# A change to a kernel

A Trainium2 kernel in raw Bass. Each change is traced through the code before it is run; then its result is given, and at the end why.

## The inputs

From the reference program:

~~~python
kernel_name = 'mk_audio_tower_d1_tok_audfeat512_r4_4b8731'
~~~

The reference program's inputs, by name, type and shape:

~~~text
x: float32 [32, 375, 128]
L0_tok_W: float32 [128, 128]
L0_tok_b: float32 [128]
L0_attn_Wu: float32 [384, 128]
L0_attn_bu: float32 [384]
L0_attn_Wv: float32 [384, 128]
L0_attn_bv: float32 [384]
L0_attn_Wo: float32 [128, 384]
L0_attn_bo: float32 [128]
L0_attn_Wp: float32 [128, 1]
L0_attn_bp: float32 [128]
L0_attn_Wl: float32 [3, 128, 128]
L0_attn_bl: float32 [3, 128]
L0_attn_Wr: float32 [384, 128]
L0_attn_br: float32 [384]
L0_ffn_Wg: float32 [128, 8]
L0_ffn_bg: float32 [8]
L0_ffn_W1: float32 [8, 128, 512]
L0_ffn_b1: float32 [8, 512]
L0_ffn_W2: float32 [8, 512, 128]
L0_ffn_b2: float32 [8, 128]
~~~

## The kernel

This version passes the check below. Parts that the changes do not touch are left out, as marked.

~~~python
from contextlib import ExitStack
import concourse.bass as bass
from concourse import mybir
F32 = mybir.dt.float32
F32R = mybir.dt.float32r
I32 = mybir.dt.int32
U32 = mybir.dt.uint32
ALU = mybir.AluOpType
ACT = mybir.ActivationFunctionType
P = 128
B, L, D = 32, 375, 128
K = 128
LO = L - K + 1
HALF = LO // 2
NB = 2
TOK = NB * LO
T = B // NB
PAIRS = T // 2
CH = 384
MC = CH // P
NE, FF = 8, 512
# ... lines 22 to 24 left out
SKEW = LO + HALF
LAGS = 512
Q = 64
# ... lines 28 to 37 stand in the diff
    o_dram = nc.dram_tensor("o_dram", [CH, B, LO], F32).ap()
    comb_dram = nc.dram_tensor("comb_dram", [2, NE * GROUPS, HALF], F32).ap()
    with ExitStack() as ctx:
        def sem(name):
            return ctx.enter_context(nc.semaphore(name))
        def in_sbuf(stack):
# ... lines 44 to 50 stand in the diff
        mean_mat = sb("mean_mat", [P, P])
        ident = sb("ident", [P, P])
        row_mean = sb("row_mean", [1, P])
# ... lines 54 to 61 stand in the diff
        idx_f = lb("idx_f", [P, LAGS])
        r_h = lb("r_h", [P, LAGS])
        r_sq = lb("r_sq", [P, LAGS])
        r_ms = lb("r_ms", [P, LAGS])
# ... lines 66 to 76 left out
        ee = [lb(f"ee{s}", [P, NB, LO - 1]) for s in range(2)]
        lag_stack.close()
        w1_hi = sb("w1_hi", [P, NE, FF], F32R)
# ... lines 80 to 86 stand in the diff
        xt = [fb(f"xt{s}", [P, NB, L]) for s in range(2)]
        tn = [fb(f"tn{s}", [P, 3, NB]) for s in range(2)]
        sc = [fb(f"sc{s}", [P, NB, L]) for s in range(2)]
        ht = [fb(f"ht{s}", [P, TOK]) for s in range(2)]
        sq1 = [fb(f"sq1{s}", [P, TOK]) for s in range(2)]
        lnv1 = [fb(f"lnv1{s}", [P, TOK]) for s in range(2)]
        y01 = [fb(f"y01{s}", [P, TOK]) for s in range(2)]
# ... lines 94 to 115 stand in the diff
        y02 = sb("y02", [P, TOK])
        ys2 = sb("ys2", [P, TOK])
# ... lines 118 to 127 left out
        es = sb("es", [HALF, GROUPS])
        pr = sb("pr", [HALF, 2, GROUPS])
        oh = sb("oh", [HALF, 2, GROUPS, NE])
# ... lines 131 to 144 stand in the diff
        z_done, tau_done, coef_steps = sem("z_done"), sem("tau_done"), sem("coef_steps")
        fold_mm, fold_hi, fold_lo = sem("fold_mm"), sem("fold_hi"), sem("fold_lo")
        lag_h, lag_sq, lag_ms, lag_rms = sem("lag_h"), sem("lag_sq"), sem("lag_ms"), sem("lag_rms")
        lag_copied, lag_staged, lag_r = sem("lag_copied"), sem("lag_staged"), sem("lag_r")
        lag_add, lag_inv, lag_g, lag_mm = sem("lag_add"), sem("lag_inv"), sem("lag_g"), sem("lag_mm")
        lag_out, lag_stored = sem("lag_out"), sem("lag_stored")
        x_in = [sem(f"x_in{s}") for s in range(2)]
        conv_steps, conv_done = sem("conv_steps"), sem("conv_done")
        h_done, xc_done, sq_done, var_done = sem("h_done"), sem("xc_done"), sem("sq_done"), sem("var_done")
        ln_done, y0_done, ys_done = sem("ln_done"), sem("y0_done"), sem("ys_done")
        nt_done, w_done, xn_done = sem("nt_done"), sem("w_done"), sem("xn_done")
        hi_done, lo_done = sem("hi_done"), sem("lo_done")
        stored1 = [sem(f"stored1{s}") for s in range(2)]
        uv_mm, uv_act = sem("uv_mm"), sem("uv_act")
        u_stored = [sem(f"u_stored{s}") for s in range(2)]
# ... lines 160 to 165 stand in the diff
        w2_hi_done, w2_lo_done = sem("w2_hi_done"), sem("w2_lo_done")
        uoh_in = [sem(f"uoh_in{s}") for s in range(2)]
        y_done, att_done, h2_done = sem("y_done"), sem("att_done"), sem("h2_done")
        xc2, sq2_done, var2, ln2, y0s, yss = (sem(n) for n in ("xc2", "sq2_done", "var2", "ln2", "y0s", "yss"))
        nt2_done, w2s, xn2_done, hi2, lo2 = (sem(n) for n in ("nt2_done", "w2s", "xn2_done", "hi2", "lo2"))
        gate_mm, gate_steps, gap_exp, comb_done, combT, cT_done = (
            sem(n) for n in ("gate_mm", "gate_steps", "gap_exp", "comb_done", "combT", "cT_done"))
        comb_stored = [sem(f"comb_stored{s}") for s in range(2)]
        cb_in = [sem(f"cb_in{s}") for s in range(2)]
        up_mm, hid_h, hid_l, down_mm = sem("up_mm"), sem("hid_h"), sem("hid_l"), sem("down_mm")
        scaled_done, added = sem("scaled_done"), sem("added")
        out_stored = [sem(f"out_stored{s}") for s in range(2)]
        H_CR, XN_CR, XC_CR, UV_CR, UM_CR, EV_CR, W_CR, DMA_CR = 4, 2, 2, 4, 14, 4, 1, 16
        def m(a, n):
            return mat_sb[:, a:a + n]
# ... lines 181 to 184 left out
        def _(sp):
            for s in range(2):
                sp.sem_inc(stored1[s], DMA_CR)
                sp.sem_inc(u_stored[s], DMA_CR)
# ... lines 189 to 194 stand in the diff
            for s in range(2):
                sp.dma_start(xt[s][:], x[:, NB * s:NB * s + NB, :]).then_inc(x_in[s], 16)
            def store_h(g):
                for s in range(2):
                    t = 2 * g + s
                    sp.wait_ge(h_done, H_CR + 2 * t + 2)
                    sp.dma_start(h_dram[bass.ds(t, 1)].rearrange("a p n -> (a p) n"), ht[s][:]).then_inc(stored1[s], 16)
            with sp.Fori(0, PAIRS - 1) as g:
                for s in range(2):
                    t = 2 * g + s
                    sp.wait_ge(conv_done, 2 * t + 2)
                    sp.dma_start(xt[s][:], x[:, bass.ds(NB * (t + 2), NB), :]).then_inc(x_in[s], 16)
                store_h(g)
            store_h(PAIRS - 1)
            sp.wait_ge(lag_out, MC)
# ... lines 210 to 235 stand in the diff
                    sp.dma_start(o_groups[bass.ds(3 * i + q, 1)].rearrange("a p q l -> (a p) q l"), ot[q][:]
                                 ).then_inc(o_stored[q], 16)
# ... lines 238 to 256 stand in the diff
                sp.wait_ge(cT_done, t + 1)
                sp.dma_start(comb_dram[s], cT[:]).then_inc(comb_stored[s], 16)
# ... lines 259 to 269 stand in the diff
                    t = 2 * i + s
                    if load:
# ... lines 272 to 283 left out
            for s in range(2):
                sp.wait_ge(out_stored[s], 16 * PAIRS)
        @block.gpsimd
        def _(pool):
            pool.sem_inc(h_done, H_CR)
            pool.memset(mean_mat[:], 1.0 / D).then_inc(consts, 1)
            pool.memset(row_mean[:], 1.0 / D).then_inc(consts, 1)
# ... lines 291 to 313 left out
            def pair(g, par, ahead=True):
                for s in range(2):
                    t = 2 * g + s
                    pool.wait_ge(y0_done, t + 1)
                    pool.tensor_tensor(sq1[s][:], y01[s][:], y01[s][:], ALU.mult).then_inc(ys_done, 1)
                if ahead:
                    scale_h(g + 1)
                for s in range(2):
                    t = 2 * g + s
                    pool.wait_ge(xn_done, XN_CR + t + 1)
                    if not isinstance(g, int) or g > 0:
                        pool.wait_ge(uv_mm, 14 * g)
# ... lines 326 to 336 left out
            pool.wait_ge(uv_act, UV_CR + 7 * T)
            for s in range(2):
                pool.wait_ge(u_stored[s], DMA_CR + 16 * PAIRS)
                pool.wait_ge(stored1[s], DMA_CR + 16 * PAIRS)
            def stage_v(i, first):
# ... lines 342 to 354 stand in the diff
                    if e == 0:
                        if not first:
                            pool.wait_ge(out_stored[s], 16 * i)
                        src = h2[s]
                    else:
                        pool.wait_ge(added, NE * t + e)
                        src = acc[s]
                    pool.tensor_tensor(acc[s][:], src[:], scaled[e % 2][:], ALU.add).then_inc(added, 1)
# ... lines 363 to 374 left out
        def _(pe):
# ... lines 376 to 379 left out
            pe.sem_inc(xc_done, XC_CR)
            pe.sem_inc(uv_mm, UM_CR)
            XC1, VAR1, UV = bank[0:2], bank[2:4], bank[4:8]
            NET = VAR1[1]
# ... lines 384 to 388 left out
            HU = UVG // 2
# ... lines 390 to 420 left out
            def project(g, par, ahead=True, net=None, last=False):
                for k in range(14):
# ... lines 423 to 435 left out
                    if c == 0:
                        pe.wait_ge(hi_done, t + 1)
                        pe.wait_ge(lo_done, t + 1)
                    pe.wait_ge(uv_act, 7 * t + c + 1)
                    ps = UV[(14 * par + k) % 4]
                    if c < MC:
                        split_product(ps[:, 0:TOK], uvg_hi[:, P * c:P * c + P], uvg_lo[:, P * c:P * c + P],
                                      hi, lo, True, True).then_inc(uv_mm, 1)
                    else:
# ... lines 445 to 448 left out
                        pe.matmul(ps[0:HALF, 0:CH], tl, uvg_hi[:, CH:2 * CH], start=False, stop=True
                                  ).then_inc(uv_mm, 1)
            net_ms(0)
            centred(0)
            variance(0, 1)
# ... lines 454 to 460 stand in the diff
            project(PAIRS - 2, 0, ahead=False)
            project(PAIRS - 1, 1, ahead=False, last=True)
            pe.wait_ge(uv_act, UV_CR + 7 * T)
            pe.wait_ge(lag_out, MC)
            def toeplitz(i):
                for r in range(GI):
                    if r == GI // 2:
# ... lines 468 to 474 stand in the diff
                        pe.wait_ge(v_staged, 3 * i + r // 4 + 1)
                    ps = bank[r % 4]
# ... lines 477 to 483 stand in the diff
            with pe.Fori(0, IT) as i:
# ... lines 485 to 497 stand in the diff
                if not (isinstance(t, int) and t < 1):
                    pe.wait_ge(xn2_done, t)
                pe.matmul(XC[:, 0:TOK], centre[:], h2[s][:], start=True, stop=True).then_inc(xc2, 1)
            def prep_var(t):
                pe.wait_ge(sq2_done, t + 1)
                pe.matmul(ATT[:, 0:TOK], mean_mat[:], sq2[:], start=True, stop=True).then_inc(var2, 1)
# ... lines 504 to 510 stand in the diff
                    ps = ATT[0:HALF, NE * q:NE * q + NE]
                    pe.matmul(ps, th, gh, start=True, stop=False)
                    pe.matmul(ps, th, gl, start=False, stop=False)
                    mm = pe.matmul(ps, tl, gh, start=False, stop=True)
                mm.then_inc(gate_mm, 1)
            def prep_turn(t):
                pe.wait_ge(comb_done, t + 1)
                pe.transpose(ATT[0:NE * GROUPS, 64:64 + HALF], comb[:].rearrange("p e g -> p (e g)"),
                             ident[0:HALF, 0:HALF]).then_inc(combT, 1)
            def down(t, k):
# ... lines 521 to 526 left out
                mm = split_product(DOWN[e % 2][:, 0:TOK], w2_hi[:, e, w], w2_lo[:, e, w],
                                   hid_hi[k % NR][:], hid_lo[k % NR][:], f == 0, f == FC - 1)
                mm.then_inc(down_mm, 1)
            def up(t, k, s):
                e, f = k // FC, k % FC
                if not (isinstance(t, int) and t == 0 and k < 4):
                    pe.wait_ge(hid_l, NE * FC * t + k - 3)
                split_product(UP[k % 4][:, 0:TOK], w1_hi[:, e, P * f:P * f + P], w1_lo[:, e, P * f:P * f + P],
# ... lines 535 to 551 stand in the diff
                        down(t, k - LAG)
                    elif not first:
                        down(t - 1, NE * FC + k - LAG)
# ... lines 555 to 563 stand in the diff
                for s in range(2):
                    tile(2 * i + s, s)
            tile(T - 2, 0)
# ... lines 567 to 570 left out
        def _(act):
            act.sem_inc(uv_act, UV_CR)
            act.sem_inc(toep_out, EV_CR)
# ... lines 574 to 576 left out
            UV, NET = bank[4:8], bank[3]
            act.activation(coef[:, 0], UV[2][:, 0:B], ACT.Sigmoid, bias=tok_bias[:], scale=0.1).then_inc(tau_done, 1)
            HU = UVG // 2
            act.wait_ge(iota_done, 3)
            act.activation(r_h[:], idx_f[:], ACT.Identity, bias=col(C_BP), scale=col(C_WP)).then_inc(lag_h, 1)
            act.wait_ge(lag_h, 1)
            act.activation(r_sq[:], r_h[:], ACT.Square).then_inc(lag_sq, 1)
# ... lines 584 to 589 stand in the diff
                act.activation(sq1[s][:], bank[s][:, 0:TOK], ACT.Square).then_inc(sq_done, 1)
            def rstd(g, rms=None):
                act.preload_act_table_set("natural_log_exp_and_others")
                for s in range(2):
# ... lines 594 to 596 left out
                    act.activation(lnv1[s][:], bank[2 + s][:, 0:TOK], ACT.Ln, bias=eps_col[:]).then_inc(ln_done, 1)
# ... lines 598 to 602 left out
            def project(g, par, ahead=True, net=None, last=False):
                for k in range(14):
                    if ahead and k in (9, 10):
                        square(g + 2, k - 9)
                    if net is not None and k == 4:
                        act.wait_ge(lag_mm, net + 1)
                        act.activation(r_h[:], NET[:, 0:LAGS], ACT.Identity, bias=b_layer[:]).then_inc(lag_h, 1)
# ... lines 610 to 619 left out
                    if c == 0:
                        act.wait_ge(u_stored[s], 16 * g + DMA_CR)
                    act.wait_ge(uv_mm, UM_CR + 7 * t + c + 1)
                    if c < MC:
# ... lines 624 to 630 stand in the diff
                        act.dma_start(u_dram[bass.ds(t, 1)].rearrange("a p m n -> (a p) m n"), ut[s][:]
                                      ).then_inc(u_stored[s], 16)
# ... lines 633 to 640 left out
                rstd(2 * j + 2)
                project(2 * j + 1, 1, net=j)
# ... lines 643 to 663 stand in the diff
                act.activation(sq2[:], XC[:, 0:TOK], ACT.Square).then_inc(sq2_done, 1)
            def prep_rstd(t):
                act.wait_ge(var2, t + 1)
                act.activation(lnv2[:], ATT[:, 0:TOK], ACT.Ln, bias=eps_col[:]).then_inc(ln2, 1)
# ... lines 668 to 673 left out
            def prep_hi(t, s):
                act.wait_ge(xn2_done, t + 1)
                if not (isinstance(t, int) and t < 2):
                    act.wait_ge(up_mm, NE * FC * (t - 1))
                act.activation(hl3[s][:, 0], xn2[:], ACT.Copy, bias=1.0).then_inc(hi2, 1)
# ... lines 679 to 694 stand in the diff
                    if not (isinstance(t, int) and t == 0 and k < NR):
                        act.wait_ge(down_mm, j - NR + 1)
                    act.activation(hid_hi[k % NR][:], bank[k % 4][:, 0:TOK], ACT.Relu).then_inc(hid_h, 1)
            act.preload_act_table_set("natural_log_exp_and_others")
# ... lines 699 to 706 stand in the diff
                    tile(2 * i + s, s, True)
            tile(T - 2, 0, True)
            tile(T - 1, 1, False)
        @block.vector
# ... lines 711 to 716 stand in the diff
            dve.wait_ge(iota_done, 2)
            dve.tensor_copy(idx_f[:], idx_i[:]).then_inc(iota_done, 1)
# ... lines 719 to 729 left out
            for j in range(1, 7):
                step(dve.scalar_tensor_tensor(den[:, j], pw[:, j], 1.0, den[:, j - 1], ALU.add, ALU.mult))
                step(dve.tensor_tensor(pw[:, j + 1], pw[:, j], pw[:, j], ALU.mult))
            step(dve.tensor_scalar(coef[:, 1], pw[:, 7], -1.0, None, ALU.mult))
# ... lines 734 to 742 stand in the diff
            def net_norm(l):
                dve.wait_ge(lag_rms, l + 1)
# ... lines 745 to 748 left out
                dve.scalar_tensor_tensor(r_g[:], r_h[:], 0.0, r_inv[:], ALU.max, ALU.mult).then_inc(lag_g, 1)
            def conv(i):
                for s in range(2):
# ... lines 752 to 754 left out
                    dve.tensor_copy(tn[s][:], coef[:, :, bass.ds(NB * t, NB)]).then_inc(conv_steps, 1)
                    for b in range(NB):
                        if b == 0:
                            dve.wait_ge(conv_steps, 5 * t + 1)
                        dve.scalar_tensor_tensor(ee[s][:, b], xt[s][:, b, 0:LO - 1], tn[s][:, 1, b:b + 1],
                                                 xt[s][:, b, K:L], ALU.mult, ALU.add).then_inc(conv_steps, 1)
                        dve.tensor_tensor_scan(sc[s][:, b, 0:K], tn[s][:, 0, b:b + 1].to_broadcast([P, K]),
                                               xt[s][:, b, 0:K], 0.0, ALU.mult, ALU.add).then_inc(conv_steps, 1)
# ... lines 763 to 767 left out
            def norm1(g, par):
# ... lines 769 to 781 left out
                for s in range(2):
                    t = 2 * g + s
                    dve.wait_ge(hi_done, t + 1)
                    dve.scalar_tensor_tensor(hl1[par][s][:, 1], xn1[s][:], 1.0, hl1[par][s][:, 0].bitcast(F32),
                                             ALU.add, ALU.subtract).then_inc(lo_done, 1)
# ... lines 787 to 790 left out
            with dve.Fori(0, 3) as j:
# ... lines 792 to 795 left out
                norm1(2 * j + 2, 0)
# ... lines 797 to 809 stand in the diff
                        dve.wait_ge(w1_hi_done, i + 1)
                        w = bass.ds(i, 1)
# ... lines 812 to 823 stand in the diff
                dve.wait_ge(uoh_in[s], 80 * (i + 1))
                if not (isinstance(t, int) and t < 2):
# ... lines 826 to 828 left out
            def prep_nt(t):
                dve.wait_ge(yss, t + 1)
                dve.scalar_tensor_tensor(nt2[:], ATT[:, 0:TOK], LN_EPS, ys2[:], ALU.add, ALU.mult).then_inc(nt2_done, 1)
            def prep_w(t):
                dve.wait_ge(nt2_done, t + 1)
                dve.scalar_tensor_tensor(nt2[:], nt2[:], -3.0, y02[:], ALU.add, ALU.mult).then_inc(w2s, 1)
            def prep_xn(t):
                dve.wait_ge(w2s, t + 1)
                if not (isinstance(t, int) and t < 1):
                    dve.wait_ge(lo2, t)
                dve.scalar_tensor_tensor(xn2[:], XC[:, 0:TOK], -0.5, nt2[:], ALU.mult, ALU.mult).then_inc(xn2_done, 1)
            def prep_lo(t, s):
                dve.wait_ge(hi2, t + 1)
                dve.scalar_tensor_tensor(hl3[s][:, 1], xn2[:], 1.0, hl3[s][:, 0].bitcast(F32), ALU.add, ALU.subtract
                                         ).then_inc(lo2, 1)
            G_A = 2
            route_steps, top_steps = sem("route_steps"), sem("top_steps")
            def prep_top(t):
                dve.wait_ge(gate_mm, t + 1)
                dve.tensor_copy(lg[:], ATT[0:HALF, 0:NE * GROUPS].rearrange("p (g e) -> p g e", e=NE)
                                ).then_inc(gate_steps, 1)
                dve.wait_ge(gate_steps, G_A * t + 1)
                dve.memset(turn[:], 0.0)
                for g in range(GROUPS):
                    dve.max(top[:, g], lg[:, g]).then_inc(top_steps, 1)
            def prep_index(t):
                dve.wait_ge(top_steps, 8 * t + GROUPS)
                dve.memset(turn[:], 0.0)
                for g in range(GROUPS):
                    dve.max_index(topi[:, g], top[:, g], lg[:, g]).then_inc(top_steps, 1)
                dve.tensor_tensor(gap[:], top[:, :, 1], top[:, :, 0], ALU.subtract).then_inc(gate_steps, 1)
            def prep_comb(t):
                S = 8
                def bc(v):
                    return v.unsqueeze(2).to_broadcast([HALF, GROUPS, NE])
                dve.wait_ge(top_steps, 8 * t + 8)
                dve.tensor_copy(topf[:], topi[:]).then_inc(route_steps, 1)
                dve.wait_ge(gap_exp, t + 1)
                dve.tensor_scalar(es[:], ed[:], 1.0, None, ALU.add).then_inc(route_steps, 1)
                dve.wait_ge(route_steps, S * t + 2)
                dve.reciprocal(pr[:, 0], es[:]).then_inc(route_steps, 1)
                dve.wait_ge(route_steps, S * t + 3)
                dve.tensor_tensor(pr[:, 1], ed[:], pr[:, 0], ALU.mult).then_inc(route_steps, 1)
                for j in range(2):
                    dve.tensor_tensor(oh[:, j], iota_e[0:HALF], bc(topf[:, :, j]), ALU.is_equal).then_inc(route_steps, 1)
                dve.wait_ge(route_steps, S * t + 6)
                for j in range(2):
                    dve.tensor_tensor(oh[:, j], oh[:, j], bc(pr[:, j]), ALU.mult).then_inc(route_steps, 1)
                dve.wait_ge(route_steps, S * t + 8)
                if not (isinstance(t, int) and t < 1):
                    dve.wait_ge(combT, t)
                dve.tensor_tensor(comb[:].rearrange("p e g -> p g e"), oh[:, 0], oh[:, 1], ALU.add).then_inc(comb_done, 1)
            def prep_turn(t):
                dve.wait_ge(combT, t + 1)
                dve.tensor_copy(cT[:], ATT[0:NE * GROUPS, 64:64 + HALF]).then_inc(cT_done, 1)
            def scale(t, e, s, i):
                dve.wait_ge(down_mm, NE * FC * t + FC * e + FC)
                dve.wait_ge(cb_in[s], 16 * i + 16)
                if not (isinstance(t, int) and t == 0 and e < 2):
                    dve.wait_ge(added, NE * t + e - 1)
# ... lines 889 to 913 stand in the diff
                    dve.wait_ge(hid_h, j + 1)
                    if not (isinstance(t, int) and t == 0 and k < NR):
                        dve.wait_ge(down_mm, j - NR + 1)
                    dve.scalar_tensor_tensor(hid_lo[k % NR][:], bank[k % 4][:, 0:TOK], 0.0,
                                             hid_hi[k % NR][:].bitcast(F32), ALU.max, ALU.subtract
                                             ).then_inc(hid_l, 1)
                    if k % FC == 3:
                        if k > 4:
# ... lines 922 to 942 stand in the diff
                for s in range(2):
                    tile(2 * i + s, s, i)
            tile(T - 2, 0, PAIRS - 1)
            tile(T - 1, 1, PAIRS - 1, prep=False)
            scale(T - 1, NE - 1, 1, PAIRS - 1)
def kernel(**inputs):
# ... lines 949 to 952 left out
    def lay(v):
        return np.ascontiguousarray(v)
    def by_part(v):
        return v.reshape(-1, P).T
    arrays = {
        "x_t": lay(a["x"].transpose(2, 0, 1)),
# ... lines 959 to 966 stand in the diff
        "rows": lay(np.concatenate([a["L0_attn_bu"], a["L0_attn_bv"], a["L0_ffn_bg"]])[None]),
        "b1": lay(a["L0_ffn_b1"]),
        "w1": lay(a["L0_ffn_W1"].transpose(1, 0, 2)),
# ... lines 970 to 977 left out
~~~

## The check

Each version is built for the chip and then run in the instruction-level simulator with its race detector on. The run must end, and the outputs must be finite and agree with the reference within bounds. A version can fail by a data race, a semaphore race, a deadlock, NaN or inf, wrong values, a read of memory that it has not written, or a refusal by the build. The simulator fills memory that was never written with NaN and refuses most reads of bytes that still belong to an earlier tile.

## Change 1, to the kernel above

~~~diff
--- before.py
+++ after.py
@@ -28,10 +28,10 @@
 QG = 4
 GR = CH // QG
 IT, GI = NE, GR // NE
-M_TOK, M_L0, M_R, M_UVG, M_O, M_END = 0, 128, 512, 896, 1672, 2056
+M_TOK, M_L0, M_R, M_UVG, M_END = 0, 128, 512, 896, 1672
 UVG = 2 * CH + NE
 C_TOKB, C_WP, C_BP, C_BL, C_BR, C_BO, C_B2, C_END = 0, 1, 2, 3, 6, 9, 10, 18
-def build(nc, x, feat, mats, cols, rows, b1, w1, w2, out):
+def build(nc, x, feat, mats, wo, cols, rows, b1, w1, w2, out):
     h_dram = nc.dram_tensor("h_dram", [T, P, TOK], F32).ap()
     u_dram = nc.dram_tensor("u_dram", [T, P, MC, TOK], F32).ap()
     lag_dram = nc.dram_tensor("lag_dram", [CH, LAGS], F32).ap()
@@ -44,7 +44,7 @@
             return lambda name, shape, dt=F32: stack.enter_context(nc.sbuf_tensor(name, shape, dt))
         bank = [ctx.enter_context(nc.psum_tensor(f"bank{i}", [P, 512], F32)) for i in range(8)]
         sb = in_sbuf(ctx)
-        mat_sb = sb("mat_sb", [P, M_END])
+        wo_sb = sb("wo_sb", [P, MC, P])
         col_sb = sb("col_sb", [P, C_END])
         row_sb = sb("row_sb", [1, UVG])
         centre = sb("centre", [P, P])
@@ -54,8 +54,8 @@
         eps_col = sb("eps_col", [P, 1])
         one_col = sb("one_col", [P, 1])
         iota_e = sb("iota_e", [P, GROUPS, NE])
-        uvg_hi = sb("uvg_hi", [P, UVG], F32R)
-        uvg_lo = sb("uvg_lo", [P, UVG], F32R)
+        gate_hi = sb("gate_hi", [P, NE], F32R)
+        gate_lo = sb("gate_lo", [P, NE], F32R)
         lag_stack = ExitStack()
         lb = in_sbuf(lag_stack)
         idx_i = lb("idx_i", [P, LAGS], I32)
@@ -80,7 +80,7 @@
         w1_lo = sb("w1_lo", [P, NE, FF], F32R)
         early = ExitStack()
         eb = in_sbuf(early)
-        V = eb("V", [HALF, 2, CH, B])
+        V = eb("V", [HALF, CH, 2, B])
         first = ExitStack()
         fb = in_sbuf(first)
         iota_i = fb("iota_i", [P, GROUPS, NE], I32)
@@ -94,22 +94,27 @@
         xn1 = [fb(f"xn1{s}", [P, TOK]) for s in range(2)]
         hl1 = [[fb(f"hl1{par}{s}", [P, 2, TOK], F32R) for s in range(2)] for par in range(2)]
         ut = [fb(f"ut{s}", [P, MC, TOK]) for s in range(2)]
+        uvg_hi = fb("uvg_hi", [P, UVG], F32R)
+        uvg_lo = fb("uvg_lo", [P, UVG], F32R)
+        mat_sb = fb("mat_sb", [P, M_END])
         first.close()
         third = ExitStack()
         hb = in_sbuf(third)
-        TR = 4
+        TR = 6
         skew = [hb(f"skew{r}", [P, QG, Q + Q + SKEW]) for r in range(TR)]
         ot = [hb(f"ot{q}", [P, 4, LO]) for q in range(3)]
-        vst = [hb(f"vst{q}", [HALF, 2, 16, B]) for q in range(3)]
+        vst = [hb(f"vst{q}", [HALF, 16, 2, B]) for q in range(3)]
         w1_raw = hb("w1_raw", [P, FF])
-        b1_raw = hb("b1_raw", [1, FF])
+        b1_raw = row_sb[:, 0:FF]
         third.close()
         early.close()
         w2_hi = sb("w2_hi", [P, NE, FF], F32R)
         w2_lo = sb("w2_lo", [P, NE, FF], F32R)
-        uu = [sb(f"uu{s}", [P, MC, TOK]) for s in range(2)]
+        w2_raw = [sb(f"w2_raw{k}", [P, FF]) for k in range(2)]
+        uu0, hh0 = sb("uu0", [P, MC, TOK]), sb("hh0", [P, TOK])
+        uu = [uu0, sb("uu1", [P, MC, TOK])]
         oo = [sb(f"oo{s}", [P, MC, TOK]) for s in range(2)]
-        hh = [sb(f"hh{s}", [P, TOK]) for s in range(2)]
+        hh = [hh0, sb("hh1", [P, TOK])]
         h2 = [sb(f"h2{s}", [P, TOK]) for s in range(2)]
         sq2 = sb("sq2", [P, TOK])
         lnv2 = sb("lnv2", [P, TOK])
@@ -131,14 +136,12 @@
         comb = sb("comb", [HALF, NE, GROUPS])
         cT = sb("cT", [NE * GROUPS, HALF])
         cb = [sb(f"cb{s}", [P, NE, TOK]) for s in range(2)]
-        staging = ExitStack()
-        w2_raw = [in_sbuf(staging)(f"w2_raw{k}", [P, FF]) for k in range(2)]
-        staging.close()
         NR = 4
         hid_hi = [sb(f"hid_hi{r}", [P, TOK], F32R) for r in range(NR)]
         hid_lo = [sb(f"hid_lo{r}", [P, TOK], F32R) for r in range(NR)]
         scaled = [sb(f"scaled{r}", [P, TOK]) for r in range(2)]
         acc = [sb(f"acc{s}", [P, TOK]) for s in range(2)]
+        wo_in = sem("wo_in")
         mats_in, cols_in, feat_in = sem("mats_in"), sem("cols_in"), sem("feat_in")
         consts = sem("consts")
         iota_done = sem("iota_done")
@@ -160,6 +163,7 @@
         skew_in = [sem(f"skew_in{r}") for r in range(TR)]
         v_staged = sem("v_staged")
         toep_mm, toep_out, skew_ready = sem("toep_mm"), sem("toep_out"), sem("skew_ready")
+        skew_wide = sem("skew_wide")
         o_stored = [sem(f"o_stored{q}") for q in range(3)]
         w1_in, w1_mm, w1_hi_done, w1_lo_done = (sem(n) for n in ("w1_in", "w1_mm", "w1_hi_done", "w1_lo_done"))
         w2_in = [sem(f"w2_in{k}") for k in range(2)]
@@ -189,6 +193,7 @@
             for q in range(3):
                 sp.sem_inc(o_stored[q], DMA_CR)
             sp.dma_start(mat_sb[:], mats).then_inc(mats_in, 16)
+            sp.dma_start(wo_sb[:], wo).then_inc(wo_in, 16)
             sp.dma_start(col_sb[:], cols).then_inc(cols_in, 16)
             sp.dma_start(row_sb[:], rows).then_inc(cols_in, 16)
             sp.dma_start(featT[:], feat).then_inc(feat_in, 16)
@@ -210,26 +215,41 @@
             sp.dma_start(lag_dram.rearrange("(m p) n -> p m n", p=P), lag_sb[:]).then_inc(lag_stored, 16)
             sp.wait_ge(lag_stored, 16)
             def load_skew(g, r):
-                width = SKEW + Q
-                dst = skew[r][0:Q, :, Q:Q + width] if r % 2 == 0 else skew[r][Q:P, :, 0:width]
-                src = bass.AP(lag_dram.tensor, lag_dram.offset + QG * g * LAGS, [[1, Q], [LAGS, QG], [1, width]])
-                sp.dma_start(dst, src).then_inc(skew_in[r], 16)
+                if r % 2 == 0:
+                    n, width, dst = Q, SKEW + Q, skew[r % TR][0:Q, :, Q:Q + SKEW + Q]
+                else:
+                    n, width = Q // 2, SKEW + Q + Q // 2
+                    dst = skew[r % TR][Q:Q + n, :, 0:width]
+                src = bass.AP(lag_dram.tensor, lag_dram.offset + QG * g * LAGS, [[1, n], [LAGS, QG], [1, width]])
+                sp.dma_start(dst, src).then_inc(skew_in[r % TR], 16)
             def load_w1(e):
                 sp.dma_start(w1_raw[:], w1[:, bass.ds(e, 1)].rearrange("p a n -> p (a n)")).then_inc(w1_in, 16)
-                sp.dma_start(b1_raw[:], b1[bass.ds(e, 1), :]).then_inc(w1_in, 16)
+                sp.dma_start(b1_raw, b1[bass.ds(e, 1), :]).then_inc(w1_in, 16)
+            def load_w2(i):
+                for k in range(2):
+                    sp.dma_start(w2_raw[k][:], w2[:, bass.ds(2 * i - NE + k, 1)].rearrange("p a n -> p (a n)")
+                                 ).then_inc(w2_in[k], 16)
             o_groups = o_dram.rearrange("(n q c) b l -> n (c b) q l", q=4, c=QG)
+            sp.wait_ge(lo_done, T)
             for s in range(2):
-                sp.wait_ge(u_stored[s], DMA_CR + 16 * PAIRS)
                 sp.wait_ge(stored1[s], DMA_CR + 16 * PAIRS)
-            sp.wait_ge(uv_mm, UM_CR + 7 * T)
             for r in range(TR):
+                if r == 4:
+                    for s in range(2):
+                        sp.wait_ge(u_stored[s], DMA_CR + 16 * PAIRS)
+                    sp.wait_ge(uv_mm, UM_CR + 7 * T)
                 load_skew(r, r)
             load_w1(0)
-            def toeplitz(i, more):
+            def toeplitz(i, more, second=False):
                 for q in range(3):
-                    for r in range(TR):
-                        if more or q < 2:
-                            g = GI * i + 4 * q + r
+                    if second and q == 1:
+                        sp.wait_ge(v_staged, 12)
+                        if not isinstance(i, int):
+                            sp.wait_ge(w2_lo_done, 2 * i - NE + W_CR)
+                        load_w2(i)
+                    for r in range(4 * q, 4 * q + 4):
+                        if more or r < GI - TR:
+                            g = GI * i + r
                             sp.wait_ge(toep_mm, g + 1)
                             load_skew(g + TR, r)
                     sp.wait_ge(toep_out, EV_CR + GI * i + 4 * q + 4)
@@ -238,19 +258,27 @@
                 if more:
                     sp.wait_ge(w1_mm, i + 1)
                     load_w1(i + 1)
-            with sp.Fori(0, IT - 1) as i:
+            def load_uh(t, s):
+                sp.dma_start(uu[s][:], u_dram[bass.ds(t, 1)].rearrange("a p m n -> (a p) m n")).then_inc(uoh_in[s], 16)
+                sp.dma_start(hh[s][:], h_dram[bass.ds(t, 1)].rearrange("a p n -> (a p) n")).then_inc(uoh_in[s], 16)
+            def load_o(t, s):
+                for c in range(MC):
+                    sp.dma_start(oo[s][:, c].rearrange("p (b l) -> p b l", b=NB),
+                                 o_dram[P * c:P * c + P, bass.ds(NB * t, NB), :]).then_inc(uoh_in[s], 16)
+            with sp.Fori(0, IT // 2) as i:
                 toeplitz(i, True)
-            toeplitz(IT - 1, False)
-            for k in range(2):
-                sp.dma_start(w2_raw[k][:], w2[:, k]).then_inc(w2_in[k], 16)
+            with sp.Fori(IT // 2, IT - 1) as i:
+                toeplitz(i, True, True)
+            load_uh(0, 0)
+            sp.wait_ge(w2_lo_done, 6 + W_CR)
+            toeplitz(IT - 1, False, True)
+            sp.wait_ge(v_staged, 3 * IT)
+            load_uh(1, 1)
             for q in range(3):
                 sp.wait_ge(o_stored[q], DMA_CR + 16 * IT)
             def load_uoh(t, s):
-                sp.dma_start(uu[s][:], u_dram[bass.ds(t, 1)].rearrange("a p m n -> (a p) m n")).then_inc(uoh_in[s], 16)
-                for c in range(MC):
-                    sp.dma_start(oo[s][:, c].rearrange("p (b l) -> p b l", b=NB),
-                                 o_dram[P * c:P * c + P, bass.ds(NB * t, NB), :]).then_inc(uoh_in[s], 16)
-                sp.dma_start(hh[s][:], h_dram[bass.ds(t, 1)].rearrange("a p n -> (a p) n")).then_inc(uoh_in[s], 16)
+                load_uh(t, s)
+                load_o(t, s)
             def spread_comb(t, s, i):
                 if not (isinstance(t, int) and t < 2):
                     sp.wait_ge(scaled_done, NE * (t - 1))
@@ -259,11 +287,8 @@
                 sp.wait_ge(comb_stored[s], 16 * i + 16)
                 flat = bass.AP(comb_dram.tensor, comb_dram.offset + s * NE * TOK, [[0, P], [1, NE * TOK]])
                 sp.dma_start(cb[s][:].rearrange("p e n -> p (e n)"), flat).then_inc(cb_in[s], 16)
-            load_uoh(0, 0)
-            load_uoh(1, 1)
-            for e in range(2, NE):
-                sp.wait_ge(w2_lo_done, e - 1)
-                sp.dma_start(w2_raw[e % 2][:], w2[:, e]).then_inc(w2_in[e % 2], 16)
+            load_o(0, 0)
+            load_o(1, 1)
             spread_comb(0, 0, 0)
             def tiles(i, prep_last, load):
                 for s in range(2):
@@ -342,13 +367,14 @@
                 for q in range(3):
                     if not first:
                         pool.wait_ge(toep_mm, GI * i + 4 * q + 4 - GI)
-                    pool.tensor_copy(vst[q][:], V[:, :, bass.ds(48 * i + 16 * q, 16), :]).then_inc(v_staged, 1)
+                    pool.tensor_copy(vst[q][:], V[:, bass.ds(48 * i + 16 * q, 16)]).then_inc(v_staged, 1)
             stage_v(0, True)
             with pool.Fori(1, IT) as i:
                 stage_v(i, False)
             def gated(t, s, i):
                 pool.wait_ge(uoh_in[s], 80 * (i + 1))
-                pool.tensor_tensor(uu[s][:], uu[s][:], oo[s][:], ALU.mult).then_inc(y_done, 1)
+                for c in range(MC):
+                    pool.tensor_tensor(uu[s][:, c], uu[s][:, c], oo[s][:, c], ALU.mult).then_inc(y_done, 1)
             def experts(t, s, i, more, first):
                 for e in range(NE):
                     pool.wait_ge(scaled_done, NE * t + e + 1)
@@ -454,7 +480,7 @@
             centred(1)
             variance(1, None)
             pe.wait_ge(tau_done, 1)
-            pe.wait_ge(fold_lo, 2)
+            pe.wait_ge(fold_lo, 3)
             with pe.Fori(0, 3) as j:
                 project(2 * j, 0)
                 project(2 * j + 1, 1, net=j)
@@ -468,7 +494,7 @@
                         pe.wait_ge(w1_in, 32 * i + 32)
                         pe.wait_ge(w1_lo_done, i + W_CR)
                         pe.matmul(bank[4][:], centre[:], w1_raw[:], start=True, stop=False)
-                        pe.matmul(bank[4][:], row_mean[:], b1_raw[:], start=False, stop=True).then_inc(w1_mm, 1)
+                        pe.matmul(bank[4][:], row_mean[:], b1_raw, start=False, stop=True).then_inc(w1_mm, 1)
                     pe.wait_ge(skew_ready, GI * i + r + 1)
                     pe.wait_ge(toep_out, GI * i + r + 1)
                     if r % 4 == 0:
@@ -477,7 +503,7 @@
                     for k in range(2):
                         for c in range(QG):
                             mm = pe.matmul(ps[32 * c:32 * c + 32, 0:LO],
-                                           vst[r // 4][:, k, QG * (r % 4) + c, :],
+                                           vst[r // 4][:, QG * (r % 4) + c, k, :],
                                            skew[r % TR][0:HALF, c, Q + HALF * k:Q + HALF * k + LO],
                                            start=k == 0, stop=k == 1, skip_group_check=True)
                     mm.then_inc(toep_mm, 1)
@@ -485,13 +511,14 @@
                 toeplitz(i)
             pe.wait_ge(toep_out, EV_CR + GR)
             pe.wait_ge(w1_lo_done, W_CR + NE)
+            pe.wait_ge(wo_in, 16)
             UP, DOWN, ATT, XC = bank[0:4], bank[4:6], bank[6], bank[7]
             def prep_att(t, s):
-                pe.wait_ge(y_done, t + 1)
                 if not (isinstance(t, int) and t < 1):
                     pe.wait_ge(cT_done, t)
                 for c in range(MC):
-                    mm = pe.matmul(ATT[:, 0:TOK], m(M_O + P * c, P), uu[s][:, c], start=c == 0, stop=c == MC - 1)
+                    pe.wait_ge(y_done, MC * t + c + 1)
+                    mm = pe.matmul(ATT[:, 0:TOK], wo_sb[:, c], uu[s][:, c], start=c == 0, stop=c == MC - 1)
                 mm.then_inc(att_done, 1)
             def prep_xc(t, s):
                 pe.wait_ge(h2_done, t + 1)
@@ -504,7 +531,7 @@
             def prep_gate(t, s):
                 pe.wait_ge(hi2, t + 1)
                 pe.wait_ge(lo2, t + 1)
-                gh, gl = uvg_hi[:, 2 * CH:UVG], uvg_lo[:, 2 * CH:UVG]
+                gh, gl = gate_hi[:], gate_lo[:]
                 for q in range(GROUPS):
                     th = hl3[s][:, 0, HALF * q:HALF * q + HALF]
                     tl = hl3[s][:, 1, HALF * q:HALF * q + HALF]
@@ -535,17 +562,22 @@
                               hl3[s][:, 0], hl3[s][:, 1], True, True).then_inc(up_mm, 1)
             LAG = 3
             def tile(t, s, prep=True, first=False):
+                d = 3 if first else 0
                 for k in range(NE * FC):
+                    if first and k == 1:
+                        prep_gate(0, 0)
+                    if first and k == 3:
+                        prep_turn(0)
                     if prep:
-                        if k == 1:
+                        if k == 1 + d:
                             prep_att(t + 1, 1 - s)
-                        if k == 5:
+                        if k == 5 + d:
                             prep_xc(t + 1, 1 - s)
-                        if k == 8:
+                        if k == 8 + d:
                             prep_var(t + 1)
-                        if k == 19:
+                        if k == 19 + d:
                             prep_gate(t + 1, 1 - s)
-                        if k == 26:
+                        if k == 26 + d:
                             prep_turn(t + 1)
                     up(t, k, s)
                     if k >= LAG:
@@ -555,9 +587,9 @@
             prep_att(0, 0)
             prep_xc(0, 0)
             prep_var(0)
-            prep_gate(0, 0)
-            prep_turn(0)
-            pe.wait_ge(w2_lo_done, NE)
+            pe.wait_ge(w2_lo_done, W_CR + NE)
+            pe.wait_ge(hi2, 1)
+            pe.wait_ge(lo2, 1)
             tile(0, 0, first=True)
             tile(1, 1)
             with pe.Fori(1, PAIRS - 1) as i:
@@ -584,6 +616,7 @@
             for k in range(2):
                 act.wait_ge(fold_mm, k + 1)
                 act.activation(uvg_hi[:, k * HU:(k + 1) * HU], UV[k][:, 0:HU], ACT.Copy).then_inc(fold_hi, 1)
+            act.activation(gate_hi[:], UV[1][:, HU - NE:HU], ACT.Copy).then_inc(fold_hi, 1)
             def square(g, s):
                 t = 2 * g + s
                 act.wait_ge(xc_done, XC_CR + t + 1)
@@ -624,7 +657,7 @@
                         act.activation(ut[s][:, c], ps[:, 0:TOK], ACT.Silu).then_inc(uv_act, 1)
                     else:
                         q = c - MC
-                        act.activation(V[:, q % 2, :, bass.ds(NB * t + q // 2, 1)].rearrange("p c a -> p (c a)"),
+                        act.activation(V[:, :, q % 2, bass.ds(NB * t + q // 2, 1)].rearrange("p c a -> p (c a)"),
                                        ps[0:HALF, 0:CH], ACT.Silu).then_inc(uv_act, 1)
                     if c == MC:
                         act.wait_ge(uv_act, UV_CR + 7 * t + MC)
@@ -643,21 +676,39 @@
             rstd(PAIRS - 1, 3)
             project(PAIRS - 2, 0, ahead=False)
             project(PAIRS - 1, 1, ahead=False, last=True)
-            def toeplitz(i):
+            def widen(i, r):
+                b = skew[r % TR]
+                act.wait_ge(skew_in[r % TR], 16 * (2 * i + r // TR) + 16)
+                act.activation(b[Q + 32:P, :, 0:SKEW + Q], b[Q:Q + 32, :, 32:SKEW + Q + 32], ACT.Copy
+                               ).then_inc(skew_wide, 1)
+            def toeplitz(i, more, second=False):
                 for r in range(GI):
                     if r % 4 == 0:
                         act.wait_ge(o_stored[r // 4], 16 * i + DMA_CR)
                     act.wait_ge(toep_mm, GI * i + r + 1)
                     act.activation(ot[r // 4][:, r % 4, ::-1], bank[r % 4][:, 0:LO], ACT.Copy).then_inc(toep_out, 1)
+                    if r % 2 == 1:
+                        if r + 2 < GI:
+                            widen(i, r + 2)
+                        elif more:
+                            widen(i + 1, 1)
                     if r == GI // 2:
                         act.wait_ge(w1_mm, i + 1)
                         act.activation(w1_hi[:, bass.ds(i, 1)].rearrange("p a n -> p (a n)"), bank[4][:], ACT.Copy
                                        ).then_inc(w1_hi_done, 1)
-            with act.Fori(0, IT) as i:
-                toeplitz(i)
-            for e in range(NE):
-                act.wait_ge(w2_in[e % 2], 16 * (e // 2) + 16)
-                act.activation(w2_hi[:, e], w2_raw[e % 2][:], ACT.Copy).then_inc(w2_hi_done, 1)
+                    if second and r in (8, 10):
+                        k = (r - 8) // 2
+                        act.wait_ge(w2_in[k], 16 * (i - IT // 2) + 16)
+                        act.activation(w2_hi[:, bass.ds(2 * i - NE + k, 1)].rearrange("p a n -> p (a n)"), w2_raw[k][:],
+                                       ACT.Copy).then_inc(w2_hi_done, 1)
+            for s in range(2):
+                act.wait_ge(u_stored[s], DMA_CR + 16 * PAIRS)
+            widen(0, 1)
+            with act.Fori(0, IT // 2) as i:
+                toeplitz(i, True)
+            with act.Fori(IT // 2, IT - 1) as i:
+                toeplitz(i, True, True)
+            toeplitz(IT - 1, False, True)
             ATT, XC = bank[6], bank[7]
             def prep_sq(t):
                 act.wait_ge(xc2, t + 1)
@@ -679,16 +730,19 @@
             def prep_exp(t):
                 act.wait_ge(gate_steps, 2 * t + 2)
                 act.activation(ed[:], gap[:], ACT.Exp).then_inc(gap_exp, 1)
-            def tile(t, s, prep):
+            def tile(t, s, prep, first=False):
+                d = 3 if first else 0
                 for k in range(NE * FC):
+                    if first and k == 3:
+                        prep_exp(0)
                     if prep:
-                        if k == 6:
+                        if k == 6 + d:
                             prep_sq(t + 1)
-                        if k == 9:
+                        if k == 9 + d:
                             prep_rstd(t + 1)
-                        if k == 16:
+                        if k == 16 + d:
                             prep_hi(t + 1, 1 - s)
-                        if k == 23:
+                        if k == 23 + d:
                             prep_exp(t + 1)
                     j = NE * FC * t + k
                     act.wait_ge(up_mm, j + 1)
@@ -699,8 +753,7 @@
             prep_sq(0)
             prep_rstd(0)
             prep_hi(0, 0)
-            prep_exp(0)
-            tile(0, 0, True)
+            tile(0, 0, True, True)
             tile(1, 1, True)
             with act.Fori(1, PAIRS - 1) as i:
                 for s in range(2):
@@ -711,6 +764,7 @@
         def _(dve):
             dve.sem_inc(xn_done, XN_CR)
             dve.sem_inc(w1_lo_done, W_CR)
+            dve.sem_inc(w2_lo_done, W_CR)
             dve.memset(eps_col[:], LN_EPS)
             dve.wait_ge(cols_in, 32)
             dve.tensor_scalar(tok_bias[:], col(C_TOKB), 0.1, -3.0, ALU.mult, ALU.add).then_inc(coef_steps, 1)
@@ -734,9 +788,11 @@
             step(dve.reciprocal(coef[:, 2], den[:, 6]))
             HU = UVG // 2
             for k in range(2):
-                dve.wait_ge(fold_hi, k + 1)
+                dve.wait_ge(fold_hi, 2 * k + 1)
                 dve.tensor_tensor(uvg_lo[:, k * HU:(k + 1) * HU], bank[4 + k][:, 0:HU],
                                   uvg_hi[:, k * HU:(k + 1) * HU].bitcast(F32), ALU.subtract).then_inc(fold_lo, 1)
+            dve.tensor_tensor(gate_lo[:], bank[5][:, HU - NE:HU], gate_hi[:].bitcast(F32), ALU.subtract
+                              ).then_inc(fold_lo, 1)
             def net_copy(l):
                 dve.wait_ge(lag_ms, l + 1)
                 dve.tensor_copy(r_ms[:], bank[3][:, 0:LAGS]).then_inc(lag_copied, 1)
@@ -797,13 +853,14 @@
                 net_copy(j + 1)
             norm1(PAIRS - 1, 1)
             net_norm(3)
-            def toeplitz(i):
+            def toeplitz(i, second=False):
                 for r in range(GI):
                     b = skew[r % TR]
-                    dve.wait_ge(skew_in[r % TR], 16 * (3 * i + r // TR) + 16)
                     if r % 2 == 0:
+                        dve.wait_ge(skew_in[r % TR], 16 * (2 * i + r // TR) + 16)
                         ins = dve.tensor_copy(b[Q:P, :, Q:Q + SKEW], b[0:Q, :, 2 * Q:2 * Q + SKEW])
                     else:
+                        dve.wait_ge(skew_wide, GI // 2 * i + (r + 1) // 2)
                         ins = dve.tensor_copy(b[0:Q, :, Q:Q + SKEW], b[Q:P, :, 0:SKEW])
                     ins.then_inc(skew_ready, 1)
                     if r == GI // 2 + 2:
@@ -812,12 +869,18 @@
                         dve.tensor_tensor(w1_lo[:, w].rearrange("p a n -> p (a n)"), bank[4][:],
                                           w1_hi[:, w].rearrange("p a n -> p (a n)").bitcast(F32), ALU.subtract
                                           ).then_inc(w1_lo_done, 1)
-            with dve.Fori(0, IT) as i:
+                if second:
+                    for k in range(2):
+                        e = 2 * i - NE + k
+                        w = bass.ds(e, 1)
+                        dve.wait_ge(w2_hi_done, e + 1)
+                        dve.tensor_tensor(w2_lo[:, w].rearrange("p a n -> p (a n)"), w2_raw[k][:],
+                                          w2_hi[:, w].rearrange("p a n -> p (a n)").bitcast(F32), ALU.subtract
+                                          ).then_inc(w2_lo_done, 1)
+            with dve.Fori(0, IT // 2) as i:
                 toeplitz(i)
-            def split_w2(e):
-                dve.wait_ge(w2_hi_done, e + 1)
-                dve.tensor_tensor(w2_lo[:, e], w2_raw[e % 2][:], w2_hi[:, e].bitcast(F32), ALU.subtract
-                                  ).then_inc(w2_lo_done, 1)
+            with dve.Fori(IT // 2, IT) as i:
+                toeplitz(i, True)
             ATT, XC = bank[6], bank[7]
             def prep_h2(t, s, i):
                 dve.wait_ge(att_done, t + 1)
@@ -889,25 +952,33 @@
                 dve.scalar_tensor_tensor(scaled[e % 2][:], bank[4 + e % 2][:, 0:TOK], col(C_B2 + e), cb[s][:, e],
                                          ALU.add, ALU.mult).then_inc(scaled_done, 1)
             def tile(t, s, i, prep=True, first=False):
+                d = 3 if first else 0
                 for k in range(NE * FC):
+                    if first and k == 1:
+                        prep_top(0)
+                        prep_index(0)
+                    if first and k == 2:
+                        prep_comb(0)
+                    if first and k == 3:
+                        prep_turn(0)
                     if prep:
-                        if k == 3:
+                        if k == 3 + d:
                             prep_h2(t + 1, 1 - s, i if s == 0 else i + 1)
-                        if k == 12:
+                        if k == 12 + d:
                             prep_nt(t + 1)
-                        if k == 13:
+                        if k == 13 + d:
                             prep_w(t + 1)
-                        if k == 14:
+                        if k == 14 + d:
                             prep_xn(t + 1)
-                        if k == 17:
+                        if k == 17 + d:
                             prep_lo(t + 1, 1 - s)
-                        if k == 20:
+                        if k == 20 + d:
                             prep_top(t + 1)
-                        if k == 21:
+                        if k == 21 + d:
                             prep_index(t + 1)
-                        if k == 24:
+                        if k == 24 + d:
                             prep_comb(t + 1)
-                        if k == 28:
+                        if k == 28 + d:
                             dve.wait_ge(comb_stored[s], 16 * i + 16)
                             prep_turn(t + 1)
                     j = NE * FC * t + k
@@ -922,21 +993,11 @@
                             scale(t, k // FC - 1, s, i)
                         elif not first:
                             scale(t - 1, NE - 1, 1 - s, i if s == 1 else i - 1)
-            for e in range(3):
-                split_w2(e)
             prep_h2(0, 0, 0)
-            for e in range(3, 6):
-                split_w2(e)
             prep_nt(0)
             prep_w(0)
             prep_xn(0)
-            split_w2(6)
             prep_lo(0, 0)
-            split_w2(7)
-            prep_top(0)
-            prep_index(0)
-            prep_comb(0)
-            prep_turn(0)
             tile(0, 0, 0, first=True)
             tile(1, 1, 0)
             with dve.Fori(1, PAIRS - 1) as i:
@@ -959,8 +1020,8 @@
         "feat": lay(a["x"][:, -1, :].T),
         "mats": lay(np.concatenate(
             [a["L0_tok_W"].T, *(w.T for w in a["L0_attn_Wl"]), a["L0_attn_Wr"].T, a["L0_attn_Wu"].T,
-             a["L0_attn_Wv"].T, a["L0_ffn_Wg"],
-             a["L0_attn_Wo"].T.reshape(MC, P, P).transpose(1, 0, 2).reshape(P, CH)], axis=1)),
+             a["L0_attn_Wv"].T, a["L0_ffn_Wg"]], axis=1)),
+        "wo": lay(a["L0_attn_Wo"].T.reshape(MC, P, P).transpose(1, 0, 2)),
         "cols": lay(np.concatenate(
             [by_part(a[n]) for n in ("L0_tok_b", "L0_attn_Wp", "L0_attn_bp", "L0_attn_bl", "L0_attn_br",
                                      "L0_attn_bo", "L0_ffn_b2")], axis=1)),
~~~

### Trace

1. Hunks in order.
   - Constants: `M_O` dropped; `wo` becomes an argument.
   - Persistent SBUF: `mat_sb` out, `wo_sb` in; `uvg_hi/lo` out, `gate_hi/lo` in.
   - `V` and `vst` get layout channel, half, batch. `uvg_*` and `mat_sb` join `first`. `TR` goes 4→6. `b1_raw` aliases `row_sb`.
   - `w2_raw`, `uu0`, `hh0` are placed early; `staging` is gone. New semaphores `wo_in`, `skew_wide`.
   - SP: half-height odd skew loads, earlier start, `load_w2` inside toeplitz, `load_uh`/`load_o` split.
   - Pool: `gated` raises `y_done` three times.
   - PE: `fold_lo` 3, `wo_sb`, `gate_hi`, first-tile offsets.
   - ACT: third `fold_hi`, `widen`, w2 split inside the loop, `prep_exp(0)` inside the tile.
   - DVE: matching waits, w2 splits inside the loop, routing of tile 0 inside the tile.

2. Space. Persistent: 1536+72+3104+4·512+8+128+64 = 6960. w1 adds 32768 → 39728; V adds 384·2·32·4 = 98304 → 138032. `third`: skew 6·8000 = 48000, ot 11904, vst 3·4096 = 12288, w1_raw 2048, together 74240 → 212272. The Trainium skill (SBUF) gives about 208 KiB, about 212,800 B, usable, so about 500 B remain. Rounding of the small tiles to 32 B costs about 80 B. `first` totals 72688 → 210720. Both fit; a separate 2048 B `b1_raw` would not have.

3. What do the early skew loads overwrite? Offsets in `first`: iota_i 0, xt 128, tn 6128, sc 6176, ht 12176, sq1 16144, lnv1 20112, y01 24080, xn1 28048, hl1 32016, ut 47888, uvg_hi 59792, uvg_lo 62896, mat_sb 66000. Slots 0..3 end at 32000, inside xn1. SP waits `lo_done, T` and `stored1`; the last `lo_done` follows `hi_done`, xn1 and the whole normalisation chain, so every reader up to xn1 is finished, and ht's stores too. Slots 4 and 5 (32000..48000) meet the end of xn1, finished as above, hl1 and the start of ut; the `r == 4` waits on `u_stored` and on all of `uv_mm` cover hl1 and ut.

4. ot lies at 48000..59904, on ut and the start of uvg_hi. ACT waits both `u_stored` before `widen(0, 1)`, and each ot write follows `toep_mm`, later on PE than all projection. vst at 59904..72192 is on uvg and mat_sb; Pool waits `uv_act, UV_CR + 7*T`, after all projection matmuls. The `M_R` matmuls of `last=True` are in omitted lines of `project`; the printed code does not show their place against the final projection matmul. w1_raw follows `lag_out` and `uv_mm` on SP. `row_sb` feeds the weight fold; its overwrite comes after all `uv_mm`.

5. Skew contents. Even slots as before. Odd: partitions 64+p, p<32, columns x<468 hold lag[p+x]; the highest index is 31+467 = 498 < 512. `widen` copies columns 32..467 to partitions 96..127, giving lag[p+32+x]. DVE then copies 64..127 columns 0..371 to 0..63 columns 64..435. PE reads partitions 0..123, columns 64..435: all written. Starts 64 and 96 are quadrant starts.

6. Skew counts. Each slot is loaded twice per iteration: target 16(2i+r//6)+16. For i=0, r=0: 16; r=6: 32; i=1, r=0: 48. The last trip loads only r<6, groups 90..95. `GI // 2 * i + (r+1)//2` gives 1,2,..6 at i=0 and 7 at i=1, r=1; ACT issues widen 1,3,5,7,9,11, then next 1. At i=7, r=11 `more` is false, so none is left over. Slot reuse waits `toep_mm, g + 1`, which follows skew_ready, itself after widen.

7. Can ACT's widen deadlock? `widen(i, r+2)` needs the load SP issues while handling r-4, gated by `toep_mm` of r-4 and earlier `toep_out`. At r=9, widen 11 needs the r=5 load, after SP's q==1 wait on `w2_lo_done`. That wait concerns the preceding iteration, whose DVE split needs only ACT's r=8 and r=10 copies there. No cycle.

8. w2. SP waits at i=4: 1 (the credit), i=5: 3, i=6: 5, before i=7: 7, each equal to one plus completed experts. `w2_in[k]` targets 16,32,48,64. ACT at r=8 waits for a load issued at q==1, which needs only four evacuations of that iteration. DVE waits `e + 1`, up to 8. PE waits 9 = 1+8.
   Overwrite of V: channel c sits at 39728+256c. `v_staged, 12` frees channels 0..191, to 88880. w2_hi/lo end at 72496, w2_raw 76592, uu0 82544, hh0 84528. uu1 reaches 90480, past that, but `load_uh(1, 1)` waits `v_staged, 3 * IT`. ACT's and DVE's w2 writes are ordered through `w2_in`.

9. V indexing. ACT writes `V[:, :, q % 2, ...]`, Pool copies `V[:, bass.ds(48*i+16*q, 16)]` of [16,2,32] into vst, PE takes `[.., QG*(r%4)+c, k, :]`: 124×32, the same data as before.

10. Fold. ACT raises `fold_hi` 1, 2, 3; DVE waits 1, then 3. Could ACT and DVE meet in bank 5? The Trainium skill (PSUM) makes two engines in one bank and quadrant an error, reads included. DVE's wait for 3 puts both bank-5 reads after ACT's gate copy. Columns 380..387 are uvg 768..775. `fold_lo` totals 3, and PE waits 3 before reusing the banks.

11. `y_done`: three per tile, PE waits 3t+c+1; t=1: 4,5,6. If an omitted SP reload waits on `y_done`, that is not visible. `uoh_in`: 32+48 = 80 per tile, waits 80(i+1). wo is P×MC×P with the old columns; PE waits `wo_in, 16`.

12. First tile. PE: up 0, gate (k=1), up 1, up 2, turn (k=3). DVE k=1 waits gate_mm, raises gate_steps 2; ACT does relu 0..2, then `prep_exp(0)`; DVE at k=2 waits gap_exp. PE at k=3 waits comb_done, supplied by DVE k=2. PE's ups for k<4 need no `hid_l`. `prep_att(1)` at k=4 waits cT_done 1 from DVE k=3. SP's comb spread feeds `cb_in` before scale at k=7. ATT is free at the gate because lo2 follows DVE's prep_nt read; hl3 is ready by `hi2, 1` and `lo2, 1`.
   Shifted tail: hi 19, lo 20, gate 22, top 23, index 24, exp 26, comb 27, PE turn 29, DVE turn 31, all under 32 and in dependency order. ys2 is needed at DVE k=15, before scale(2) waits on `added`.

13. Weighing: no fault appears in printed lines. The riskiest access is slots 4..5 over hl1 and ut, closed by the `r == 4` waits, together with w2 over live V, closed by `sp.wait_ge(v_staged, 12)`. The thin margin and the omitted reload and `M_R` lines leave some doubt. The forecast is that the version passes.

Verdict before the run: it passes the check (chance of passing: 83 in 100).

### Result

The version passed the check.

## Why change 1 passed

A near version failed with a data race:

~~~text
PsumBankConflict: PSUM bank conflict (core 0): DVE READ(bank5) and the earlier Activation READ(bank5) both use PSUM bank 5, partitions 0-31, and nothing orders them: the earlier instruction is Activation instruction #6 and engine DVE is only synchronized with Activation instructions through #5.
Prior Instruction I-3728 : ACT Activation out=[dt.float32r@gate_hi_set:[[8, 128], [1, 8]]] in=[dt.float32@bank5_set+380:[[512, 128], [1, 8]], 0, 1, 0] func=ActivationFunctionType.Copy  update:S[fold_hi]++1
[cut]
~~~

From that version to this one:

~~~diff
--- before.py
+++ after.py
@@ -789,8 +789,7 @@
             HU = UVG // 2
             for k in range(2):
-                dve.wait_ge(fold_hi, k + 1)
+                dve.wait_ge(fold_hi, 2 * k + 1)
                 dve.tensor_tensor(uvg_lo[:, k * HU:(k + 1) * HU], bank[4 + k][:, 0:HU],
                                   uvg_hi[:, k * HU:(k + 1) * HU].bitcast(F32), ALU.subtract).then_inc(fold_lo, 1)
-            dve.wait_ge(fold_hi, 3)
             dve.tensor_tensor(gate_lo[:], bank[5][:, HU - NE:HU], gate_hi[:].bitcast(F32), ALU.subtract
                               ).then_inc(fold_lo, 1)
~~~

The new `gate_hi` copy makes ACT read bank 5 a second time. ACT raises `fold_hi` to 1 after its bank 4 copy, to 2 after `uvg_hi[:, k * HU:(k + 1) * HU]` from bank 5, and to 3 after `act.activation(gate_hi[:], UV[1][:, HU - NE:HU], ACT.Copy)`, again from bank 5. DVE subtracts from `bank[4 + k]`, so its k = 1 read is in bank 5 as well.

The near version waited `k + 1`, that is 2, before that read and placed `dve.wait_ge(fold_hi, 3)` only before the `gate_lo` subtraction. The value 2 says nothing about the third copy. The message names that pair: a DVE read and ACT's read at `bank5_set+380` into `gate_hi_set`, in partitions 0-31. Column 380 is 388 - 8, which is `HU - NE`.

This version waits `2 * k + 1`, giving 1 and then 3, so both DVE reads of bank 5 follow both ACT reads. The removed later wait is covered by the same 3.

The deciding rule is in the message and in the Trainium skill (PSUM): two engines in one bank and quadrant collide unless ordered, and two reads count. In the kernel before the change ACT read bank 5 once in the fold, so `fold_hi` 2 was enough. Whether the near version collides on a chip is not run.

The trace in hindsight. The forecast was right. Step 10 decided it: it took `fold_hi` as 1, 2, 3, with DVE waiting 1 and then 3, and applied the rule that two reads in one bank collide. Recounted and agreeing: 212272 B against about 212,800 B, the `TR` counts 16, 32, 48, the `w2_lo_done` waits 1, 3, 5, 7 and 9, and the shifted tile-0 steps 19 to 31. Step 13 ranked other accesses as riskiest and did not single out bank 5. Steps 4 and 11 left the `M_R` matmuls and the SP reload open because their lines are left out; the pass shows that neither fails in the simulator.

To carry over. When a change adds another read of a PSUM bank on one engine, check that another engine's read of that bank and quadrant is ordered against it, here by waiting for the count of the last read, even if the data it needs was ready at a lower count.
